# Start-up reordering of the GRU and FFN kernel: weight loads split per half, bias rows pre-added, and the first group's low input parts moved from VectorE to GpSimd

A Trainium2 kernel in raw Bass, reviewed for correctness before it was run.

## The reference

~~~python
import numpy as np
import jax
import jax.numpy as jnp
def _softmax(x, axis=-1):
    return jax.nn.softmax(x, axis=axis)
def _gelu(x):
    return jax.nn.gelu(x, approximate=True)
def _silu(x):
    return jax.nn.silu(x)
def _sigmoid(x):
    return jax.nn.sigmoid(x)
def _layernorm(x, axis=-1, eps=1e-05):
    m = jnp.mean(x, axis=axis, keepdims=True)
    v = jnp.var(x, axis=axis, keepdims=True)
    return (x - m) / jnp.sqrt(v + eps)
def _scatter_add(tgt, idx, src, axis=0):
    return tgt.at[idx].add(src)
def _segment_sum(src, seg, n):
    return jax.ops.segment_sum(src, seg, n)
kernel_name = 'mk_adaln_ffn_d1_seqx_r8_eb8bde'
def setup_inputs(seed: int=0):
    np.random.seed(seed)
    _w = jnp.asarray
    def _rec_inputs():
        import jax
        import jax.numpy as jnp
        _rk = jax.random.key(seed)
        x = -1.394e-06 + 0.9999 * jax.random.normal(jax.random.fold_in(_rk, 1), (128, 32, 256), jnp.float32)
        _lenS = 32 - jax.random.randint(jax.random.fold_in(_rk, 7), (128,), 0, max(1, 32 // 4) + 1, jnp.int32)
        _lenS2 = 32 - jax.random.randint(jax.random.fold_in(_rk, 8), (128,), 0, max(1, 32 // 4) + 1, jnp.int32)
        cond_2048 = -0.00499425 + 1.0058 * jax.random.normal(jax.random.fold_in(_rk, 11), (128, 256), jnp.float32)
        return (x, cond_2048)
    x, cond_2048 = _rec_inputs()
    def _L0_cond_setup():
        import jax, jax.numpy as jnp
        import numpy as np
        B, T, D = (16, 128, 256)
        key = jax.random.key(seed)
        k0, k1, k2, k3 = jax.random.split(key, 4)
        scale = 1.0 / np.sqrt(D)
        return {'initial_state': jax.random.normal(k0, (B, D), jnp.float32), 'inputs': jax.random.normal(k1, (B, T, D), jnp.float32), 'W_ih': jax.random.normal(k2, (D, 3 * D), jnp.float32) * scale, 'W_hh': jax.random.normal(k3, (D, 3 * D), jnp.float32) * scale, 'b_ih': jnp.zeros((3 * D,), jnp.float32), 'b_hh': jnp.zeros((3 * D,), jnp.float32)}
    _L0_cond_all = _L0_cond_setup()
    _L0_cond_in = {k: v for k, v in _L0_cond_all.items() if k in ('W_ih', 'W_hh', 'b_ih', 'b_hh')}
    del _L0_cond_all
    def _L0_ffn_setup():
        import jax, jax.numpy as jnp
        import numpy as np
        GROUP_SIZE = 64
        def ternary_quant(w_fp32, g=GROUP_SIZE):
            w = w_fp32.astype(jnp.bfloat16)
            w_g = w.reshape(-1, g)
            scale = jnp.clip(jnp.mean(jnp.abs(w_g), axis=-1, keepdims=True), 1e-08, None)
            q = jnp.clip(jnp.round(w_g / scale), -1, 1)
            w_hat = (q * scale).reshape(w.shape)
            return w + jax.lax.stop_gradient(w_hat - w)
        def rms_norm(x):
            eps = jnp.finfo(x.dtype).eps.astype(jnp.float32)
            xf = x.astype(jnp.float32)
            inv = jax.lax.rsqrt(jnp.mean(xf * xf, axis=-1, keepdims=True) + eps)
            return (xf * inv).astype(x.dtype)
        key = jax.random.key(seed)
        k1, k2, k3 = jax.random.split(key, 3)
        B, S, D = (2, 256, 256)
        H = 4 * D
        x = jax.random.normal(k1, (B, S, D), dtype=jnp.float32).astype(jnp.bfloat16)
        w_gate_up = jax.random.normal(k2, (2 * H, D), dtype=jnp.float32) * 0.02
        w_proj = jax.random.normal(k3, (D, H), dtype=jnp.float32) * 0.02
        return {'x': x, 'w_gate_up': w_gate_up, 'w_proj': w_proj}
    _L0_ffn_all = _L0_ffn_setup()
    _L0_ffn_in = {k: v for k, v in _L0_ffn_all.items() if k in ('w_gate_up', 'w_proj')}
    del _L0_ffn_all
    return {'x': x, 'cond_2048': cond_2048, 'L0_cond_W_ih': _L0_cond_in['W_ih'], 'L0_cond_W_hh': _L0_cond_in['W_hh'], 'L0_cond_b_ih': _L0_cond_in['b_ih'], 'L0_cond_b_hh': _L0_cond_in['b_hh'], 'L0_ffn_w_gate_up': _L0_ffn_in['w_gate_up'], 'L0_ffn_w_proj': _L0_ffn_in['w_proj']}
def reference(x, cond_2048, L0_cond_W_ih, L0_cond_W_hh, L0_cond_b_ih, L0_cond_b_hh, L0_ffn_w_gate_up, L0_ffn_w_proj):
    import jax
    import jax.numpy as jnp
    def _L0_cond_ref(initial_state, inputs, W_ih, W_hh, b_ih, b_hh):
        import jax, jax.numpy as jnp
        import numpy as np
        B, T, D = (16, 128, 256)
        def cell(h, x):
            gi = x @ W_ih + b_ih
            gh = h @ W_hh + b_hh
            i_r, i_z, i_n = jnp.split(gi, 3, axis=-1)
            h_r, h_z, h_n = jnp.split(gh, 3, axis=-1)
            r = jax.nn.sigmoid(i_r + h_r)
            z = jax.nn.sigmoid(i_z + h_z)
            n = jnp.tanh(i_n + r * h_n)
            h_new = (1.0 - z) * n + z * h
            return (h_new, h_new)
        xs = jnp.swapaxes(inputs, 0, 1)
        _, hs = jax.lax.scan(cell, initial_state, xs)
        return jnp.swapaxes(hs, 0, 1)
    def _L0_ffn_ref(x, w_gate_up, w_proj):
        import jax, jax.numpy as jnp
        import numpy as np
        GROUP_SIZE = 64
        def ternary_quant(w_fp32, g=GROUP_SIZE):
            w = w_fp32.astype(jnp.bfloat16)
            w_g = w.reshape(-1, g)
            scale = jnp.clip(jnp.mean(jnp.abs(w_g), axis=-1, keepdims=True), 1e-08, None)
            q = jnp.clip(jnp.round(w_g / scale), -1, 1)
            w_hat = (q * scale).reshape(w.shape)
            return w + jax.lax.stop_gradient(w_hat - w)
        def rms_norm(x):
            eps = jnp.finfo(x.dtype).eps.astype(jnp.float32)
            xf = x.astype(jnp.float32)
            inv = jax.lax.rsqrt(jnp.mean(xf * xf, axis=-1, keepdims=True) + eps)
            return (xf * inv).astype(x.dtype)
        wq_gu = ternary_quant(w_gate_up)
        gu = jnp.einsum('bsd,hd->bsh', x, wq_gu)
        gate, up = jnp.split(gu, 2, axis=-1)
        h = jax.nn.silu(gate) * up
        hn = rms_norm(h)
        wq_p = ternary_quant(w_proj)
        return jnp.einsum('bsh,dh->bsd', hn, wq_p)
    x = x + _L0_ffn_ref(_L0_cond_ref(cond_2048, x, L0_cond_W_ih, L0_cond_W_hh, L0_cond_b_ih, L0_cond_b_hh), L0_ffn_w_gate_up, L0_ffn_w_proj)
    return x
_drawn_inputs = setup_inputs
def setup_inputs(seed=0):
    import zlib
    import numpy as np
    out = dict(_drawn_inputs(seed))
    spreads = {'L0_cond_b_ih': (0.0, 0.1), 'L0_cond_b_hh': (0.0, 0.1)}
    factors = {}
    for name, (base, spread) in spreads.items():
        noise = np.random.default_rng([zlib.crc32(name.encode()), seed]).standard_normal(out[name].shape)
        drawn = base * np.exp(spread * noise) if base else spread * noise
        out[name] = jnp.asarray(drawn.astype(out[name].dtype))
    for name, factor in factors.items():
        out[name] = (out[name] * factor).astype(out[name].dtype)
    return out
~~~

## The kernel before

This version passed the check below.

~~~python
from contextlib import ExitStack
import concourse.bass as bass
from concourse import mybir
ALU = mybir.AluOpType
ACT = mybir.ActivationFunctionType
F32 = mybir.dt.float32
F32R = mybir.dt.float32r
BF16 = mybir.dt.bfloat16
P = 128
KD = 2
GS = 4
QG = 64
EPS = 2.0 ** -23
RING = 4
PE_BEFORE = [["C6", "G0", "in", "C7", "S"], ["G2", "U2", "in", "D0"],
             ["G4", "U4", "in", "D2"], ["G6", "U6", "in", "G7", "D4", "U7"]]
PE_AFTER = [["U0", "n", "G1", "U1"], ["n", "G3", "U3", "D1"], ["n", "G5", "U5", "D3"], ["n", "D5"]]
PE_LAST = [["G6", "U6", "G7", "U7"], ["D4", "D5"]]
PE_ALONE = ["G0", "C6", "U0", "G1", "C7", "U1", "S", "G2", "U2", "G3", "U3", "G4", "D0", "D1", "U4", "D2", "G5",
            "U5", "D3", "G6", "U6", "D4", "G7", "U7", "D5", "D6", "T6", "T7", "D7"]
def f32(ap):
    return ap.bitcast(F32)
def gru_ffn(nc, x, x_t, cond, cond_t, w_ih, w_hh, b_ih, b_hh, w_gate_up_t, w_proj_t, out):
    B, T, D = x.shape
    H = w_proj_t.shape[0]
    HT = H // P
    NG = T // GS
    G3 = 3 * D
    assert B == P and D == KD * P and HT == 8 and w_gate_up_t.shape[1] == 2 * H and GS == 4
    with ExitStack() as ctx:
        def sb(name, shape, dt=F32):
            return ctx.enter_context(nc.sbuf_tensor(name, shape, dt))
        def psum(name, shape):
            return ctx.enter_context(nc.psum_tensor(name, shape, F32))
        def sem(name):
            return ctx.enter_context(nc.semaphore(name))
        ps_rz = psum("ps_rz", [P, 512])
        ps_n = psum("ps_n", [P, 512])
        ps_gate = psum("ps_gate", [P, 2, 512])
        ps_up = psum("ps_up", [P, 512])
        ps_out = psum("ps_out", [P, GS, D])
        ps_hT = psum("ps_hT", [P, KD, P])
        x_all = sb("x_all", [P, T, D])
        xT_all = sb("xT_all", [P, KD, T, P])
        cT = sb("cT", [P, KD, P])
        xT_hi = sb("xT_hi", [P, 2, KD, P], F32R)
        xT_lo = sb("xT_lo", [P, 2, KD, P], F32R)
        wi_hi = sb("wi_hi", [P, KD, G3], F32R)
        wi_lo = sb("wi_lo", [P, KD, G3], F32R)
        wh_hi = sb("wh_hi", [P, KD, G3], F32R)
        wh_lo = sb("wh_lo", [P, KD, G3], F32R)
        b_row = sb("b_row", [1, 2, G3])
        ones_row = sb("ones_row", [1, P])
        bias = sb("bias", [P, 2, 512])
        ident = sb("ident", [P, P])
        ones = sb("ones", [P, 1])
        table = sb("table", [P, 1])
        rz = sb("rz", [P, 2 * D])
        r_hn = sb("r_hn", [P, D])
        n_pre = sb("n_pre", [P, D])
        n_act = sb("n_act", [P, D])
        omz = sb("omz", [P, D])
        zh = sb("zh", [P, D])
        omz_n = sb("omz_n", [P, D])
        h_nat = sb("h_nat", [P, 2, D])
        new_hi = sb("new_hi", [P, KD, GS - 1, P], F32R)
        new_lo = sb("new_lo", [P, KD, GS - 1, P], F32R)
        grp_hi = sb("grp_hi", [P, KD, GS, P], F32R)
        grp_lo = sb("grp_lo", [P, KD, GS, P], F32R)
        wguT = sb("wguT", [P, KD, 2 * H], F32R)
        wpT = sb("wpT", [P, HT, D], F32R)
        q_abs = sb("q_abs", [P, 4, 512], BF16)
        q_sign = sb("q_sign", [P, 4, 512], BF16)
        q_mean = sb("q_mean", [P, 2, 512], BF16)
        q_scale = sb("q_scale", [P, 2, 512], BF16)
        q_keep = sb("q_keep", [P, 2, 512], BF16)
        q_sk = sb("q_sk", [P, 2, 512], BF16)
        q_ones = sb("q_ones", [P, P], BF16)
        work = sb("work", [P, 8, 512])
        sg, gsg, hid, hid_sq = (work[:, 2 * i:2 * i + 2, :] for i in range(4))
        hid_hi = sb("hid_hi", [P, RING, 512], F32R)
        hid_lo = sb("hid_lo", [P, RING, 512], F32R)
        sq_sum = sb("sq_sum", [P, 512])
        ms = sb("ms", [P, GS])
        inv = sb("inv", [P, GS])
        minus_half = sb("minus_half", [P, GS])
        o_st = sb("o_st", [P, GS, D])
        wi, wh = (work[:, 4 * i:4 * i + 3, :].rearrange("p j c -> p (j c)")
                  .rearrange("p (k n) -> p k n", k=KD) for i in range(2))
        raw = x_all[:].rearrange("p t d -> p (t d)")
        wgu = raw[:, 0:KD * 2 * H].rearrange("p (k n) -> p k n", k=KD)
        wpj = raw[:, KD * 2 * H:KD * 2 * H + HT * D].rearrange("p (j d) -> p j d", j=HT)
        q_diff, q_mag = (o_st[:, 2 * i:2 * i + 2, :].rearrange("p a c -> p (a c)").bitcast(BF16)
                         .rearrange("p (a c) -> p a c", a=2) for i in range(2))
        ld_x0, ld_x1, ld_xr, ld_x, ld_c, ld_cT, ld_wi, ld_wh, ld_b = (
            sem(n) for n in ("ld_x0", "ld_x1", "ld_xr", "ld_x", "ld_c", "ld_cT", "ld_wi", "ld_wh", "ld_b"))
        ld_w = [sem(f"ld_w{i}") for i in range(5)]
        zeroed, consts = sem("zeroed"), sem("consts")
        wi_hi_ok, wi_ok, wh_hi_ok, wh_ok = sem("wi_hi_ok"), sem("wi_ok"), sem("wh_hi_ok"), sem("wh_ok")
        biased = sem("biased")
        q_sum = sem("q_sum")
        q_abs_ok, q_sign_ok, q_mean_ok = sem("q_abs_ok"), sem("q_sign_ok"), sem("q_mean_ok")
        q_scale_ok, q_keep_ok, q_sk_ok, q_w_ok = (sem(n) for n in
                                                  ("q_scale_ok", "q_keep_ok", "q_sk_ok", "q_w_ok"))
        q_diff_ok, q_mag_ok = sem("q_diff_ok"), sem("q_mag_ok")
        rz_sum, n_sum, hT = sem("rz_sum"), sem("n_sum"), sem("hT")
        rz_ok, n_ok, h_hi, x_hi = (sem(n) for n in ("rz_ok", "n_ok", "h_hi", "x_hi"))
        rz_seed, n_seed = sem("rz_seed"), sem("n_seed")
        r_hn_ok, n_pre_ok, zh_ok, omz_n_ok, h_ok, h_lo, x_lo = (
            sem(n) for n in ("r_hn_ok", "n_pre_ok", "zh_ok", "omz_n_ok", "h_ok", "h_lo", "x_lo"))
        grp_hi_ok, grp_lo_ok = sem("grp_hi_ok"), sem("grp_lo_ok")
        gate, up = sem("gate"), sem("up")
        sg_ok, hid_hi_ok, hid_sq_ok = sem("sg_ok"), sem("hid_hi_ok"), sem("hid_sq_ok")
        gsg_ok, hid_ok, hid_lo_ok = sem("gsg_ok"), sem("hid_ok"), sem("hid_lo_ok")
        sq_added, sq_last = sem("sq_added"), sem("sq_last")
        down, sq_tok, ms_ok, inv_ok, o_half, o_ok, stored = (
            sem(n) for n in ("down", "sq_tok", "ms_ok", "inv_ok", "o_half", "o_ok", "stored"))
        def up_bank(G, j):
            free = isinstance(G, int) and (G == NG - 1 and j % 2 or G == NG - 2 and j == HT - 1)
            return ps_rz if free else ps_up
        def sq_bank(G):
            return ps_n[:, 0:GS] if isinstance(G, int) and G >= NG - 2 else ps_gate[:, 1, 0:GS]
        def state(hi_lo, s):
            new, grp = (new_hi, grp_hi) if hi_lo == "hi" else (new_lo, grp_lo)
            return new[:, :, s, :] if s < GS - 1 else grp[:, :, s, :]
        units = [("gu", k, r) for r in (0, HT) for k in range(KD)]
        units += [("gu", k, r) for r in (4, HT + 4) for k in range(KD)]
        units += [("pj", 0, j) for j in range(0, HT, 2)]
        NU = len(units)
        row_tiles = (0, HT, 4, HT + 4)
        FIRST_LATE = 10
        def prepared(g, s, first):
            u = first + 2 * (GS * g + s) if isinstance(g, int) else NU
            return (u, u + 1) if 0 <= u < NU else ()
        def started(g, s):
            return prepared(g, s, 2)
        def summed(g, s):
            return prepared(g, s, 0)
        def finished(g, s):
            return prepared(g, s, -2)
        def q_sum_bank(u):
            i = 2 * (u % 2)
            return ps_out[:, i:i + 2, :].rearrange("p a d -> p (a d)")
        def unit_part(u, gate_up, proj):
            kind, k, r = units[u]
            if kind == "gu":
                return gate_up[:, k, r * P:(r + 4) * P]
            return proj[:, r:r + 2, :].rearrange("p j d -> p (j d)")
        block = ctx.enter_context(nc.Block())
        @block.sync
        def _(sp):
            gu = w_gate_up_t.rearrange("(k p) n -> p k n", p=P)
            xt = x_t.rearrange("(k p) t b -> p k t b", p=P)
            def load_gate_up(i):
                cols = slice(row_tiles[i] * P, (row_tiles[i] + 4) * P)
                sp.dma_start(wgu[:, :, cols], gu[:, :, cols]).then_inc(ld_w[i], 16)
            for i, b in enumerate((b_ih, b_hh)):
                sp.dma_start(b_row[:, i, :], b.rearrange("(o n) -> o n", o=1)).then_inc(ld_b, 16)
            sp.dma_start(wi, w_ih.rearrange("(k p) n -> p k n", p=P)).then_inc(ld_wi, 16)
            sp.dma_start(xT_all[:, :, 0:2, :], xt[:, :, 0:2, :]).then_inc(ld_x0, 16)
            sp.dma_start(cT[:], cond_t.rearrange("(k p) b -> p k b", p=P)).then_inc(ld_cT, 16)
            sp.dma_start(wh, w_hh.rearrange("(k p) n -> p k n", p=P)).then_inc(ld_wh, 16)
            sp.dma_start(h_nat[:, 1, :], cond).then_inc(ld_c, 16)
            load_gate_up(0)
            sp.dma_start(xT_all[:, :, 2:2 * GS, :], xt[:, :, 2:2 * GS, :]).then_inc(ld_x1, 16)
            for i in range(1, 4):
                load_gate_up(i)
            sp.dma_start(wpj, w_proj_t.rearrange("(j p) d -> p j d", p=P)).then_inc(ld_w[4], 16)
            sp.dma_start(xT_all[:, :, 2 * GS:T, :], xt[:, :, 2 * GS:T, :]).then_inc(ld_xr, 16)
            sp.wait_ge(q_sign_ok, NU)
            sp.dma_start(x_all[:], x).then_inc(ld_x, 16)
            def store(G):
                sp.wait_ge(o_ok, G + 1)
                sp.dma_start(out[:, bass.ts(G, GS), :], o_st[:]).then_inc(stored, 16)
            with sp.Fori(0, NG - 1) as G:
                store(G)
            for s, written in ((0, o_half), (2, o_ok)):
                sp.wait_ge(written, 1 if s == 0 else NG)
                sp.dma_start(out[:, T - GS + s:T - GS + s + 2, :], o_st[:, s:s + 2, :]).then_inc(stored, 16)
            sp.wait_ge(stored, 16 * (NG + 1))
        @block.gpsimd
        def _(pool):
            nc.gpsimd.memset(ones_row[:], 1.0).then_inc(consts, 1)
            pool.wait_ge(consts, 1)
            nc.gpsimd.memset(q_ones[:], 0.0).then_inc(zeroed, 1)
            nc.gpsimd.memset(ident[:], 0.0).then_inc(zeroed, 1)
            nc.gpsimd.memset(ones[:], 1.0).then_inc(consts, 1)
            nc.gpsimd.memset(minus_half[:], -0.5).then_inc(consts, 1)
            pool.wait_ge(zeroed, 2)
            nc.gpsimd.affine_select(out=ident[:], in_=ident[:], compare_op=ALU.not_equal, fill=1.0,
                                    base=0, pattern=[[-1, P]], channel_multiplier=1).then_inc(consts, 1)
            for h in range(P // QG):
                pool.wait_ge(consts, 4 + h)
                block_ones = q_ones[h * QG:(h + 1) * QG, h * QG:(h + 1) * QG]
                nc.gpsimd.memset(block_ones, 1.0).then_inc(consts, 1)
            def straight_through(u):
                if u == 0:
                    pool.wait_ge(consts, 6)
                b = u % 2
                pool.wait_ge(q_scale_ok, u + 1)
                if u >= 2:
                    pool.wait_ge(q_w_ok, u - 1)
                nc.gpsimd.tensor_tensor(q_diff[:, b], q_scale[:, b], q_abs[:, u % 4],
                                        ALU.subtract).then_inc(q_diff_ok, 1)
                pool.wait_ge(q_diff_ok, u + 1)
                nc.gpsimd.tensor_tensor(q_mag[:, b], q_abs[:, u % 4], q_diff[:, b],
                                        ALU.add).then_inc(q_mag_ok, 1)
            for u in range(FIRST_LATE):
                straight_through(u)
            def tile(G, j):
                n = 8 * G + j
                pool.wait_ge(hid_hi_ok, n + 1)
                nc.gpsimd.tensor_tensor(hid_lo[:, j % RING], hid[:, j % 2], f32(hid_hi[:, j % RING]),
                                        ALU.subtract).then_inc(hid_lo_ok, 1)
                if j:
                    pool.wait_ge(hid_sq_ok, n + 1)
                    if j > 1:
                        pool.wait_ge(sq_added, 7 * G + j - 1)
                    nc.gpsimd.tensor_tensor(sq_sum[:], sq_sum[:], hid_sq[:, j % 2],
                                            ALU.add).then_inc(sq_added, 1)
            def finish(G):
                pool.wait_ge(ms_ok, G + 1)
                nc.gpsimd.tensor_tensor(inv[:], ms[:], minus_half[:], ALU.pow).then_inc(inv_ok, 1)
            def iteration(g, carry):
                alone = isinstance(g, int) and g == NG
                if carry:
                    tile(g - 2, 7)
                    if not alone:
                        finish(g - 2)
                for j in range(HT - 1):
                    tile(g - 1, j)
                    if alone and j == 0:
                        finish(g - 2)
                    if isinstance(g, int) and g == 1 and j == 1:
                        for u in range(FIRST_LATE, NU):
                            straight_through(u)
            iteration(1, False)
            with pool.Fori(2, NG) as g:
                iteration(g, True)
            iteration(NG, True)
            finish(NG - 1)
        @block.scalar
        def _(act):
            def rz_gates(t):
                act.wait_ge(rz_sum, t + 1)
                nc.scalar.activation(rz[:], ps_rz[:], ACT.Sigmoid).then_inc(rz_ok, 1)
            def seed_rz(t):
                act.wait_ge(rz_ok, t)
                nc.scalar.copy(ps_rz[:], bias[:, 0, :]).then_inc(rz_seed, 1)
            def seed_n(t):
                act.wait_ge(n_pre_ok, t)
                nc.scalar.copy(ps_n[:], bias[:, 1, :]).then_inc(n_seed, 1)
            def n_gate(t):
                act.wait_ge(n_pre_ok, t + 1)
                nc.scalar.activation(n_act[:], n_pre[:], ACT.Tanh).then_inc(n_ok, 1)
            def state_hi(t, s):
                act.wait_ge(hT, t + 1)
                nc.scalar.copy(state("hi", s), ps_hT[:]).then_inc(h_hi, 1)
            def input_hi(t, b):
                nc.scalar.copy(xT_hi[:, b], xT_all[:, :, t, :]).then_inc(x_hi, 1)
            def silu_part(G, j):
                act.wait_ge(gate, 8 * G + j + 1)
                nc.scalar.activation(sg[:, j % 2], ps_gate[:, j % 2], ACT.Sigmoid).then_inc(sg_ok, 1)
            def hidden_parts(G, j):
                act.wait_ge(hid_ok, 8 * G + j + 1)
                nc.scalar.copy(hid_hi[:, j % RING], hid[:, j % 2]).then_inc(hid_hi_ok, 1)
                if j == 0:
                    if not (isinstance(G, int) and G == 0):
                        act.wait_ge(sq_tok, G)
                    nc.scalar.activation(sq_sum[:], hid[:, 0], ACT.Square).then_inc(hid_sq_ok, 1)
                    return
                if j >= 3:
                    act.wait_ge(sq_added, 7 * G + j - 2)
                elif not (isinstance(G, int) and G == 0):
                    act.wait_ge(sq_added, 7 * G)
                nc.scalar.activation(hid_sq[:, j % 2], hid[:, j % 2], ACT.Square).then_inc(hid_sq_ok, 1)
            def q_abs_of(u):
                kind, _, r = units[u]
                act.wait_ge(ld_w[row_tiles.index(r) if kind == "gu" else 4], 16)
                if u >= 4:
                    act.wait_ge(q_mag_ok, u - 3)
                    act.wait_ge(q_keep_ok, u - 3)
                nc.scalar.activation(q_abs[:, u % 4], unit_part(u, wgu, wpj), ACT.Abs).then_inc(q_abs_ok, 1)
            def q_signs(u):
                if u >= 4:
                    act.wait_ge(q_sk_ok, u - 3)
                nc.scalar.activation(q_sign[:, u % 4], unit_part(u, wgu, wpj), ACT.Sign).then_inc(q_sign_ok, 1)
            def q_means(u):
                b = u % 2
                act.wait_ge(q_sum, u + 1)
                if u >= 2:
                    act.wait_ge(q_scale_ok, u - 1)
                nc.scalar.activation(q_mean[:, b], q_sum_bank(u), ACT.Copy,
                                     scale=1.0 / QG).then_inc(q_mean_ok, 1)
            act.wait_ge(consts, 2)
            nc.scalar.activation(table[:], ones[:], ACT.Sigmoid)
            act.wait_ge(ld_wi, 16)
            for k in range(KD):
                nc.scalar.copy(wi_hi[:, k], wi[:, k]).then_inc(wi_hi_ok, 1)
            act.wait_ge(ld_x0, 16)
            input_hi(0, 0)
            act.wait_ge(biased, 1)
            nc.scalar.copy(bias[:, 0, :], ps_rz[:]).then_inc(rz_seed, 1)
            act.wait_ge(biased, 2)
            nc.scalar.copy(bias[:, 1, :], ps_n[:]).then_inc(n_seed, 1)
            act.wait_ge(ld_cT, 16)
            nc.scalar.copy(state("hi", GS - 1), cT[:]).then_inc(h_hi, 1)
            act.wait_ge(ld_wh, 16)
            for k in range(KD):
                nc.scalar.copy(wh_hi[:, k], wh[:, k]).then_inc(wh_hi_ok, 1)
            input_hi(1, 1)
            q_abs_of(0)
            q_abs_of(1)
            q_signs(0)
            q_signs(1)
            def iteration(g, ffn, carry):
                for s in range(GS):
                    t = GS * g + s
                    last = isinstance(g, int) and g == NG - 1
                    if carry and s == 0:
                        hidden_parts(g - 2, 7)
                    rz_gates(t)
                    if isinstance(g, int) and g == 0 and s == 0:
                        act.wait_ge(ld_x1, 16)
                    if isinstance(g, int) and g == 1 and s == 2:
                        act.wait_ge(ld_xr, 16)
                    if not (last and s == 3):
                        seed_rz(t + 1)
                    if not (last and s >= 2):
                        input_hi(t + 2, s % 2)
                    if ffn:
                        for u in summed(g, s):
                            q_means(u)
                    n_gate(t)
                    if not (last and s == 3):
                        seed_n(t + 1)
                    if ffn and s == 3:
                        silu_part(g - 1, 6)
                    if ffn and s:
                        hidden_parts(g - 1, 2 * s - 1)
                    if not ffn:
                        for u in summed(g, s):
                            q_means(u)
                    if ffn:
                        silu_part(g - 1, 7 if s == 3 else 2 * s)
                    state_hi(t, s)
                    if s == 3:
                        nc.scalar.copy(grp_hi[:, :, 0:3, :], f32(new_hi[:])).then_inc(grp_hi_ok, 1)
                    for u in started(g, s):
                        q_abs_of(u)
                    if ffn:
                        hidden_parts(g - 1, 2 * s)
                        if s < 3:
                            silu_part(g - 1, 2 * s + 1)
                    for u in started(g, s):
                        q_signs(u)
            iteration(0, False, False)
            iteration(1, True, False)
            with act.Fori(2, NG - 1) as g:
                iteration(g, True, True)
            iteration(NG - 1, True, True)
            hidden_parts(NG - 2, 7)
            for j in range(HT):
                silu_part(NG - 1, j)
                if j:
                    hidden_parts(NG - 1, j - 1)
            act.wait_ge(hid_ok, HT * NG)
            nc.scalar.copy(hid_hi[:, (HT - 1) % RING], hid[:, (HT - 1) % 2]).then_inc(hid_hi_ok, 1)
        @block.vector
        def _(dve):
            def candidate(t, s):
                dve.wait_ge(rz_ok, t + 1)
                dve.wait_ge(n_sum, t + 1)
                nc.vector.tensor_tensor(r_hn[:], rz[:, 0:D], ps_n[:, D:2 * D], ALU.mult).then_inc(r_hn_ok, 1)
                dve.wait_ge(r_hn_ok, t + 1)
                nc.vector.tensor_tensor(n_pre[:], r_hn[:], ps_n[:, 0:D], ALU.add).then_inc(n_pre_ok, 1)
                nc.vector.tensor_scalar(omz[:], rz[:, D:2 * D], -1.0, 1.0, ALU.mult, ALU.add)
                nc.vector.tensor_tensor(zh[:], rz[:, D:2 * D], h_nat[:, (s + 1) % 2, :],
                                        ALU.mult).then_inc(zh_ok, 1)
            def new_state(t, s):
                dve.wait_ge(n_ok, t + 1)
                dve.wait_ge(zh_ok, t + 1)
                nc.vector.tensor_tensor(omz_n[:], omz[:], n_act[:], ALU.mult).then_inc(omz_n_ok, 1)
                dve.wait_ge(omz_n_ok, t + 1)
                nc.vector.tensor_tensor(h_nat[:, s % 2, :], omz_n[:], zh[:], ALU.add).then_inc(h_ok, 1)
            def state_lo(t, s):
                dve.wait_ge(h_hi, t + 2)
                nc.vector.tensor_tensor(state("lo", s), ps_hT[:], f32(state("hi", s)),
                                        ALU.subtract).then_inc(h_lo, 1)
            def input_lo(t, b):
                dve.wait_ge(x_hi, t + 1)
                nc.vector.tensor_tensor(xT_lo[:, b], xT_all[:, :, t, :], f32(xT_hi[:, b]),
                                        ALU.subtract).then_inc(x_lo, 1)
            def gated(G, j):
                dve.wait_ge(sg_ok, 8 * G + j + 1)
                nc.vector.tensor_tensor(gsg[:, j % 2], sg[:, j % 2], ps_gate[:, j % 2],
                                        ALU.mult).then_inc(gsg_ok, 1)
            def hidden(G, j):
                n = 8 * G + j
                dve.wait_ge(gsg_ok, n + 1)
                dve.wait_ge(up, n + 1)
                if not (isinstance(G, int) and n < 2):
                    dve.wait_ge(hid_sq_ok, n - 1)
                    dve.wait_ge(hid_lo_ok, n - 1)
                nc.vector.tensor_tensor(hid[:, j % 2], gsg[:, j % 2], up_bank(G, j)[:],
                                        ALU.mult).then_inc(hid_ok, 1)
            def mean_square(G):
                dve.wait_ge(sq_tok, G + 1)
                nc.vector.tensor_scalar(ms[:], sq_bank(G), 1.0 / H, EPS, ALU.mult,
                                        ALU.add).then_inc(ms_ok, 1)
            def rows_out(G):
                dve.wait_ge(down, G + 1)
                dve.wait_ge(inv_ok, G + 1)
                if not (isinstance(G, int) and G == 0):
                    dve.wait_ge(stored, 16 * G)
                for s in range(GS):
                    last = nc.vector.scalar_tensor_tensor(
                        out=o_st[:, s, :], in0=ps_out[:, s, :], scalar=inv[:, s:s + 1],
                        in1=x_all[:, GS * G + s, :], op0=ALU.mult, op1=ALU.add)
                    if isinstance(G, int) and G == NG - 1 and s == 1:
                        last.then_inc(o_half, 1)
                last.then_inc(o_ok, 1)
            def scale_and_mask(u):
                dve.wait_ge(q_mean_ok, u + 1)
                if u >= 2:
                    dve.wait_ge(q_diff_ok, u - 1)
                nc.vector.tensor_scalar(q_scale[:, u % 2], q_mean[:, u % 2], 1e-8, None,
                                        ALU.max).then_inc(q_scale_ok, 1)
                dve.wait_ge(q_scale_ok, u + 1)
                nc.vector.scalar_tensor_tensor(out=q_keep[:, u % 2], in0=q_scale[:, u % 2],
                                               scalar=257.0 / 512.0, in1=q_abs[:, u % 4], op0=ALU.mult,
                                               op1=ALU.is_lt).then_inc(q_keep_ok, 1)
            def ternary(u):
                dve.wait_ge(q_keep_ok, u + 1)
                dve.wait_ge(q_sign_ok, u + 1)
                nc.vector.tensor_tensor(q_sk[:, u % 2], q_keep[:, u % 2], q_sign[:, u % 4],
                                        ALU.mult).then_inc(q_sk_ok, 1)
            def signed(u):
                b = u % 2
                dve.wait_ge(q_mag_ok, u + 1)
                dve.wait_ge(q_sk_ok, u + 1)
                nc.vector.tensor_tensor(unit_part(u, wguT, wpT), q_mag[:, b], q_sk[:, b], ALU.mult).then_inc(q_w_ok, 1)
            for k in range(KD):
                dve.wait_ge(wi_hi_ok, k + 1)
                nc.vector.tensor_tensor(wi_lo[:, k], wi[:, k], f32(wi_hi[:, k]), ALU.subtract).then_inc(wi_ok, 1)
            input_lo(0, 0)
            dve.wait_ge(h_hi, 1)
            nc.vector.tensor_tensor(state("lo", GS - 1), cT[:], f32(state("hi", GS - 1)),
                                    ALU.subtract).then_inc(h_lo, 1)
            for k in range(KD):
                dve.wait_ge(wh_hi_ok, k + 1)
                nc.vector.tensor_tensor(wh_lo[:, k], wh[:, k], f32(wh_hi[:, k]), ALU.subtract).then_inc(wh_ok, 1)
            input_lo(1, 1)
            dve.wait_ge(ld_c, 16)
            def iteration(g, ffn, carry):
                for s in range(GS):
                    t = GS * g + s
                    last = isinstance(g, int) and g == NG - 1
                    if ffn and s:
                        gated(g - 1, 2 * s - 1)
                        hidden(g - 1, 2 * s - 1)
                    early = ffn and s == 1
                    if early:
                        for u in finished(g, s):
                            signed(u)
                    candidate(t, s)
                    new_state(t, s)
                    if not (last and s >= 2):
                        input_lo(t + 2, s % 2)
                    if not early:
                        for u in finished(g, s)[:1]:
                            signed(u)
                    for u in summed(g, s)[:1]:
                        scale_and_mask(u)
                    if ffn:
                        gated(g - 1, 2 * s)
                        if s:
                            hidden(g - 1, 2 * s)
                        if s == 3 and not last:
                            gated(g - 1, 7)
                            hidden(g - 1, 7)
                    if carry and s == 0:
                        mean_square(g - 2)
                    state_lo(t, s)
                    if s == 3:
                        nc.vector.tensor_copy(grp_lo[:, :, 0:3, :], f32(new_lo[:])).then_inc(grp_lo_ok, 1)
                    if last and s == 3:
                        gated(g - 1, 7)
                        hidden(g - 1, 7)
                    if ffn and s == 0:
                        hidden(g - 1, 0)
                    if not early:
                        for u in finished(g, s)[1:]:
                            signed(u)
                    for u in summed(g, s)[1:]:
                        scale_and_mask(u)
                    for u in summed(g, s):
                        ternary(u)
                    if carry and s == 0:
                        rows_out(g - 2)
            iteration(0, False, False)
            dve.wait_ge(ld_xr, 16)
            iteration(1, True, False)
            dve.wait_ge(ld_x, 16)
            with dve.Fori(2, NG - 1) as g:
                iteration(g, True, True)
            iteration(NG - 1, True, True)
            for j in range(HT):
                gated(NG - 1, j)
                hidden(NG - 1, j)
                if j == 1:
                    mean_square(NG - 2)
                if j == 2:
                    rows_out(NG - 2)
            dve.wait_ge(hid_ok, HT * NG)
            dve.wait_ge(sq_added, (HT - 1) * NG - 2)
            nc.vector.tensor_tensor(hid_sq[:, (HT - 1) % 2], hid[:, (HT - 1) % 2], hid[:, (HT - 1) % 2],
                                    ALU.mult).then_inc(sq_last, 1)
            dve.wait_ge(hid_hi_ok, HT * NG)
            dve.wait_ge(hid_lo_ok, HT * NG - 1)
            nc.vector.tensor_tensor(hid_lo[:, (HT - 1) % RING], hid[:, (HT - 1) % 2],
                                    f32(hid_hi[:, (HT - 1) % RING]), ALU.subtract).then_inc(hid_lo_ok, 1)
            mean_square(NG - 1)
            rows_out(NG - 1)
        @block.tensor
        def _(pe):
            def three_passes(dst, hi, lo, w_hi, w_lo, cols, stop):
                for k in range(KD):
                    pe.matmul(dst, hi[:, k, :], w_hi[:, k, cols], start=False, stop=False, skip_group_check=True)
                    pe.matmul(dst, hi[:, k, :], w_lo[:, k, cols], start=False, stop=False, skip_group_check=True)
                for k in range(KD):
                    mm = pe.matmul(dst, lo[:, k, :], w_hi[:, k, cols], start=False, stop=stop and k == KD - 1,
                                   skip_group_check=True)
                return mm
            def input_rz(t, b):
                pe.wait_ge(rz_seed, t + 1)
                pe.wait_ge(x_lo, t + 1)
                three_passes(ps_rz[:], xT_hi[:, b], xT_lo[:, b], wi_hi, wi_lo, slice(0, 512), False)
            def input_n(t, b):
                pe.wait_ge(n_seed, t + 1)
                three_passes(ps_n[:, 0:D], xT_hi[:, b], xT_lo[:, b], wi_hi, wi_lo, slice(512, G3), False)
            def state_product(t, s):
                hi, lo = state("hi", (s - 1) % GS), state("lo", (s - 1) % GS)
                pe.wait_ge(h_hi, t + 1)
                cols = slice(0, 512)
                for k in range(KD):
                    pe.matmul(ps_rz[:], hi[:, k, :], wh_hi[:, k, cols], start=False, stop=False, skip_group_check=True)
                    pe.matmul(ps_rz[:], hi[:, k, :], wh_lo[:, k, cols], start=False, stop=False, skip_group_check=True)
                pe.wait_ge(h_lo, t + 1)
                for k in range(KD):
                    mm = pe.matmul(ps_rz[:], lo[:, k, :], wh_hi[:, k, cols], start=False, stop=(k == KD - 1),
                                   skip_group_check=True)
                mm.then_inc(rz_sum, 1)
                three_passes(ps_n[:, D:2 * D], hi, lo, wh_hi, wh_lo, slice(512, G3), True).then_inc(n_sum, 1)
            def transpose_state(t, s):
                pe.wait_ge(h_ok, t + 1)
                for k in range(KD):
                    mm = pe.transpose(ps_hT[:, k, :], h_nat[:, s % 2, k * P:(k + 1) * P], ident[:])
                mm.then_inc(hT, 1)
            def hidden_product(bank, G, j, row_tile, signal):
                for k in range(KD):
                    w = wguT[:, k, row_tile * P:(row_tile + 1) * P]
                    for i, part in enumerate((grp_hi, grp_lo)):
                        mm = pe.matmul(bank, w, part[:, k].rearrange("p s b -> p (s b)"),
                                       start=(k == 0 and i == 0), stop=(k == KD - 1 and i == 1))
                mm.then_inc(signal, 1)
            def gate_product(G, j):
                n = 8 * G + j
                if isinstance(G, int) and G == 0 and j in (0, 4):
                    pe.wait_ge(q_w_ok, j + 4)
                if j == 1 and not (isinstance(G, int) and G in (0, NG - 1)):
                    pe.wait_ge(ms_ok, G)
                if j == 0:
                    pe.wait_ge(grp_hi_ok, G + 1)
                    pe.wait_ge(grp_lo_ok, G + 1)
                if not (isinstance(G, int) and n < 2):
                    pe.wait_ge(gsg_ok, n - 1)
                hidden_product(ps_gate[:, j % 2], G, j, j, gate)
            def up_product(G, j):
                n = 8 * G + j
                alone = isinstance(G, int) and G == NG - 1
                if isinstance(G, int) and G == NG - 2 and j == HT - 1:
                    pe.wait_ge(rz_ok, T)
                elif alone:
                    pe.wait_ge(hid_ok, n - 1)
                elif not (isinstance(G, int) and n < 1):
                    pe.wait_ge(hid_ok, n)
                hidden_product(up_bank(G, j)[:], G, j, HT + j, up)
            def down_product(G, j):
                if isinstance(G, int) and G == 0:
                    pe.wait_ge(q_w_ok, HT + j // 2 + 1)
                    pe.wait_ge(q_mean_ok, NU)
                elif j == 0:
                    pe.wait_ge(o_ok, G)
                for part, ok in ((hid_hi, hid_hi_ok), (hid_lo, hid_lo_ok)):
                    pe.wait_ge(ok, 8 * G + j + 1)
                    for s in range(GS):
                        mm = pe.matmul(ps_out[:, s, :], part[:, j % RING, s * P:(s + 1) * P], wpT[:, j, :],
                                       start=(j == 0 and s % 2 == 0 and part is hid_hi),
                                       stop=(j == HT - 1 and part is hid_lo), skip_group_check=True)
                if j == HT - 1:
                    mm.then_inc(down, 1)
            def token_squares(G):
                pe.wait_ge(sq_added, 7 * (G + 1))
                if not (isinstance(G, int) and G == NG - 2):
                    pe.wait_ge(gsg_ok, 8 * (G + 1))
                for s in range(GS):
                    mm = pe.matmul(sq_bank(G)[:, s:s + 1], sq_sum[:, s * P:(s + 1) * P], ones[:],
                                   start=True, stop=True)
                mm.then_inc(sq_tok, 1)
            def last_squares(j):
                if j == HT - 2:
                    pe.wait_ge(sq_added, 7 * NG - 1)
                    pe.wait_ge(ms_ok, NG - 1)
                    squares = sq_sum[:]
                else:
                    pe.wait_ge(sq_last, 1)
                    squares = hid_sq[:, (HT - 1) % 2]
                for s in range(GS):
                    mm = pe.matmul(sq_bank(NG - 1)[:, s:s + 1], squares[:, s * P:(s + 1) * P], ones[:],
                                   start=(s == 0 and j == HT - 2), stop=(j == HT - 1), skip_group_check=True)
                if j == HT - 1:
                    mm.then_inc(sq_tok, 1)
            def q_group_sums(u):
                pe.wait_ge(q_abs_ok, u + 1)
                if u >= 2:
                    pe.wait_ge(q_mean_ok, u - 1)
                pe.matmul(q_sum_bank(u), q_ones[:], q_abs[:, u % 4],
                          start=True, stop=True).then_inc(q_sum, 1)
            def ffn_item(g, item):
                kind, j = item[0], int(item[1:] or 0)
                if kind == "G":
                    gate_product(g - 1, j)
                elif kind == "U":
                    up_product(g - 1, j)
                elif kind == "D":
                    down_product(g - 1, j)
                elif kind == "C":
                    down_product(g - 2, j)
                elif kind == "S":
                    token_squares(g - 2)
                else:
                    last_squares(j)
            def iteration(g, ffn, carry):
                for s in range(GS):
                    t = GS * g + s
                    last = isinstance(g, int) and g == NG - 1
                    state_product(t, s)
                    for u in summed(g, s):
                        q_group_sums(u)
                    before, after = PE_LAST if last and s == 3 else (PE_BEFORE[s], PE_AFTER[s])
                    for item in before:
                        if item == "in":
                            input_rz(t + 1, (s + 1) % 2)
                        elif ffn and (carry or item[0] not in "CS"):
                            ffn_item(g, item)
                    transpose_state(t, s)
                    for item in after:
                        if item == "n":
                            input_n(t + 1, (s + 1) % 2)
                        elif ffn:
                            ffn_item(g, item)
            pe.wait_ge(consts, 6)
            pe.wait_ge(ld_b, 32)
            for i in range(2):
                mm = pe.matmul(ps_rz[:], ones_row[:], b_row[:, i, 0:2 * D], start=(i == 0), stop=(i == 1))
            mm.then_inc(biased, 1)
            for i in range(2):
                mm = pe.matmul(ps_n[:, i * D:(i + 1) * D], ones_row[:], b_row[:, i, 2 * D:G3],
                               start=(i == 0), stop=(i == 1), skip_group_check=True)
            mm.then_inc(biased, 1)
            pe.wait_ge(wi_ok, KD)
            input_rz(0, 0)
            input_n(0, 0)
            pe.wait_ge(wh_ok, KD)
            iteration(0, False, False)
            iteration(1, True, False)
            with pe.Fori(2, NG - 1) as g:
                iteration(g, True, True)
            iteration(NG - 1, True, True)
            pe.wait_ge(rz_ok, T)
            pe.wait_ge(n_pre_ok, T)
            for item in PE_ALONE:
                ffn_item(NG, item)
_INS = [('x', (0, 1, 2)), ('x', (2, 1, 0)), ('cond_2048', (0, 1)), ('cond_2048', (1, 0)),
        ('L0_cond_W_ih', (0, 1)), ('L0_cond_W_hh', (0, 1)), ('L0_cond_b_ih', (0,)), ('L0_cond_b_hh', (0,)),
        ('L0_ffn_w_gate_up', (1, 0)), ('L0_ffn_w_proj', (1, 0))]
_OUTS = [((128, 32, 256), 'float32')]
def kernel(**inputs):
    import numpy as _np
    import concourse.bacc as _bacc
    from concourse import mybir as _mybir
    from concourse.bass_utils import run_bass_kernel_spmd as _run
    nc = _bacc.Bacc("TRN2", target_bir_lowering=False, num_devices=1)
    arrays, args = {}, []
    for i, (name, axes) in enumerate(_INS):
        a = _np.ascontiguousarray(_np.transpose(inputs[name], axes))
        arrays[f"in_{i}_{name}_dram"] = a
        args.append(nc.dram_tensor(f"in_{i}_{name}_dram", a.shape, _mybir.dt.from_np(a.dtype), kind="ExternalInput").ap())
    for i, (shape, dtype) in enumerate(_OUTS):
        dt = _mybir.dt.from_np(_np.dtype(dtype))
        args.append(nc.dram_tensor(f"out_{i}_dram", shape, dt, kind="ExternalOutput").ap())
    gru_ffn(nc, *args)
    r = _run(nc, [arrays], core_ids=[0])
    got = tuple(r.results[0][f"out_{i}_dram"] for i in range(len(_OUTS)))
    return got[0]
~~~

## The change

The change shortens the prologue and lightens VectorE in the first group. `w_ih` and `w_hh` arrive in two halves, each with its own semaphore, so that splitting can start on the first half. The r/z bias rows are added once on VectorE, so `ps_rz` needs one bias matmul, and the `ps_n` bias goes first. GpSimd computes the low parts of inputs 2 to 5 between its quantisation units, and VectorE takes over again from input 6.

~~~diff
--- before.py
+++ after.py
@@ -91,14 +91,15 @@
         wgu = raw[:, 0:KD * 2 * H].rearrange("p (k n) -> p k n", k=KD)
         wpj = raw[:, KD * 2 * H:KD * 2 * H + HT * D].rearrange("p (j d) -> p j d", j=HT)
         q_diff, q_mag = (o_st[:, 2 * i:2 * i + 2, :].rearrange("p a c -> p (a c)").bitcast(BF16)
                          .rearrange("p (a c) -> p a c", a=2) for i in range(2))
-        ld_x0, ld_x1, ld_xr, ld_x, ld_c, ld_cT, ld_wi, ld_wh, ld_b = (
-            sem(n) for n in ("ld_x0", "ld_x1", "ld_xr", "ld_x", "ld_c", "ld_cT", "ld_wi", "ld_wh", "ld_b"))
+        ld_x0, ld_x1, ld_xr, ld_x, ld_c, ld_cT, ld_b = (
+            sem(n) for n in ("ld_x0", "ld_x1", "ld_xr", "ld_x", "ld_c", "ld_cT", "ld_b"))
+        ld_wi, ld_wh = ([sem(f"{n}{k}") for k in range(KD)] for n in ("ld_wi", "ld_wh"))
         ld_w = [sem(f"ld_w{i}") for i in range(5)]
         zeroed, consts = sem("zeroed"), sem("consts")
         wi_hi_ok, wi_ok, wh_hi_ok, wh_ok = sem("wi_hi_ok"), sem("wi_ok"), sem("wh_hi_ok"), sem("wh_ok")
-        biased = sem("biased")
+        b_sum_ok, biased = sem("b_sum_ok"), sem("biased")
         q_sum = sem("q_sum")
         q_abs_ok, q_sign_ok, q_mean_ok = sem("q_abs_ok"), sem("q_sign_ok"), sem("q_mean_ok")
         q_scale_ok, q_keep_ok, q_sk_ok, q_w_ok = (sem(n) for n in
                                                   ("q_scale_ok", "q_keep_ok", "q_sk_ok", "q_w_ok"))
@@ -155,12 +156,14 @@
                 cols = slice(row_tiles[i] * P, (row_tiles[i] + 4) * P)
                 sp.dma_start(wgu[:, :, cols], gu[:, :, cols]).then_inc(ld_w[i], 16)
             for i, b in enumerate((b_ih, b_hh)):
                 sp.dma_start(b_row[:, i, :], b.rearrange("(o n) -> o n", o=1)).then_inc(ld_b, 16)
-            sp.dma_start(wi, w_ih.rearrange("(k p) n -> p k n", p=P)).then_inc(ld_wi, 16)
             sp.dma_start(xT_all[:, :, 0:2, :], xt[:, :, 0:2, :]).then_inc(ld_x0, 16)
+            for k in range(KD):
+                sp.dma_start(wi[:, k], w_ih[k * P:(k + 1) * P, :]).then_inc(ld_wi[k], 16)
             sp.dma_start(cT[:], cond_t.rearrange("(k p) b -> p k b", p=P)).then_inc(ld_cT, 16)
-            sp.dma_start(wh, w_hh.rearrange("(k p) n -> p k n", p=P)).then_inc(ld_wh, 16)
+            for k in range(KD):
+                sp.dma_start(wh[:, k], w_hh[k * P:(k + 1) * P, :]).then_inc(ld_wh[k], 16)
             sp.dma_start(h_nat[:, 1, :], cond).then_inc(ld_c, 16)
             load_gate_up(0)
             sp.dma_start(xT_all[:, :, 2:2 * GS, :], xt[:, :, 2:2 * GS, :]).then_inc(ld_x1, 16)
             for i in range(1, 4):
@@ -204,10 +207,15 @@
                                         ALU.subtract).then_inc(q_diff_ok, 1)
                 pool.wait_ge(q_diff_ok, u + 1)
                 nc.gpsimd.tensor_tensor(q_mag[:, b], q_abs[:, u % 4], q_diff[:, b],
                                         ALU.add).then_inc(q_mag_ok, 1)
-            for u in range(FIRST_LATE):
-                straight_through(u)
+            for s in range(GS + 1):
+                if s < GS:
+                    pool.wait_ge(x_hi, s + 3)
+                    nc.gpsimd.tensor_tensor(xT_lo[:, s % 2], xT_all[:, :, s + 2, :], f32(xT_hi[:, s % 2]),
+                                            ALU.subtract).then_inc(x_lo, 1)
+                straight_through(2 * s)
+                straight_through(2 * s + 1)
             def tile(G, j):
                 n = 8 * G + j
                 pool.wait_ge(hid_hi_ok, n + 1)
                 nc.gpsimd.tensor_tensor(hid_lo[:, j % RING], hid[:, j % 2], f32(hid_hi[:, j % RING]),
@@ -293,21 +301,21 @@
                 nc.scalar.activation(q_mean[:, b], q_sum_bank(u), ACT.Copy,
                                      scale=1.0 / QG).then_inc(q_mean_ok, 1)
             act.wait_ge(consts, 2)
             nc.scalar.activation(table[:], ones[:], ACT.Sigmoid)
-            act.wait_ge(ld_wi, 16)
-            for k in range(KD):
-                nc.scalar.copy(wi_hi[:, k], wi[:, k]).then_inc(wi_hi_ok, 1)
             act.wait_ge(ld_x0, 16)
             input_hi(0, 0)
+            for k in range(KD):
+                act.wait_ge(ld_wi[k], 16)
+                nc.scalar.copy(wi_hi[:, k], wi[:, k]).then_inc(wi_hi_ok, 1)
             act.wait_ge(biased, 1)
+            nc.scalar.copy(bias[:, 1, :], ps_n[:]).then_inc(n_seed, 1)
+            act.wait_ge(biased, 2)
             nc.scalar.copy(bias[:, 0, :], ps_rz[:]).then_inc(rz_seed, 1)
-            act.wait_ge(biased, 2)
-            nc.scalar.copy(bias[:, 1, :], ps_n[:]).then_inc(n_seed, 1)
             act.wait_ge(ld_cT, 16)
             nc.scalar.copy(state("hi", GS - 1), cT[:]).then_inc(h_hi, 1)
-            act.wait_ge(ld_wh, 16)
             for k in range(KD):
+                act.wait_ge(ld_wh[k], 16)
                 nc.scalar.copy(wh_hi[:, k], wh[:, k]).then_inc(wh_hi_ok, 1)
             input_hi(1, 1)
             q_abs_of(0)
             q_abs_of(1)
@@ -439,12 +447,15 @@
                 b = u % 2
                 dve.wait_ge(q_mag_ok, u + 1)
                 dve.wait_ge(q_sk_ok, u + 1)
                 nc.vector.tensor_tensor(unit_part(u, wguT, wpT), q_mag[:, b], q_sk[:, b], ALU.mult).then_inc(q_w_ok, 1)
+            dve.wait_ge(ld_b, 32)
+            nc.vector.tensor_tensor(b_row[:, 0, 0:2 * D], b_row[:, 0, 0:2 * D], b_row[:, 1, 0:2 * D],
+                                    ALU.add).then_inc(b_sum_ok, 1)
+            input_lo(0, 0)
             for k in range(KD):
                 dve.wait_ge(wi_hi_ok, k + 1)
                 nc.vector.tensor_tensor(wi_lo[:, k], wi[:, k], f32(wi_hi[:, k]), ALU.subtract).then_inc(wi_ok, 1)
-            input_lo(0, 0)
             dve.wait_ge(h_hi, 1)
             nc.vector.tensor_tensor(state("lo", GS - 1), cT[:], f32(state("hi", GS - 1)),
                                     ALU.subtract).then_inc(h_lo, 1)
             for k in range(KD):
@@ -464,9 +475,11 @@
                         for u in finished(g, s):
                             signed(u)
                     candidate(t, s)
                     new_state(t, s)
-                    if not (last and s >= 2):
+                    if isinstance(g, int) and g == 1 and s == 0:
+                        dve.wait_ge(x_lo, t + 2)
+                    if not (last and s >= 2) and not (isinstance(g, int) and g == 0):
                         input_lo(t + 2, s % 2)
                     if not early:
                         for u in finished(g, s)[:1]:
                             signed(u)
@@ -662,14 +675,13 @@
                             ffn_item(g, item)
             pe.wait_ge(consts, 6)
             pe.wait_ge(ld_b, 32)
             for i in range(2):
-                mm = pe.matmul(ps_rz[:], ones_row[:], b_row[:, i, 0:2 * D], start=(i == 0), stop=(i == 1))
-            mm.then_inc(biased, 1)
-            for i in range(2):
                 mm = pe.matmul(ps_n[:, i * D:(i + 1) * D], ones_row[:], b_row[:, i, 2 * D:G3],
                                start=(i == 0), stop=(i == 1), skip_group_check=True)
             mm.then_inc(biased, 1)
+            pe.wait_ge(b_sum_ok, 1)
+            pe.matmul(ps_rz[:], ones_row[:], b_row[:, 0, 0:2 * D], start=True, stop=True).then_inc(biased, 1)
             pe.wait_ge(wi_ok, KD)
             input_rz(0, 0)
             input_n(0, 0)
             pe.wait_ge(wh_ok, KD)
~~~

## The check

The check is the build for the chip, then a run in the instruction-level simulator with its race detector on. The run must end, and the outputs must be finite and agree with the reference within bounds. The ways it can end:

A. it passes
B. a data race: two accesses to the same memory (SBUF, PSUM or DRAM) that nothing orders, a PSUM bank conflict among them
C. a semaphore race: a wait that different increments can meet, or an increment or clear that is not ordered with a wait and can change what the wait sees
D. deadlock or hang: instructions wait on each other for ever, whether the build finds the cycle, the simulator stops, or the run times out
E. NaN or inf turns up in an output or on the way
F. wrong values: finite, but they differ from the reference by more than the check allows
G. a read of memory that was never written or still holds another tile's data, or an access out of bounds
H. the build refuses the kernel: no space, an operand or instruction that the hardware rules do not allow, or a check of the builder such as low-precision accumulation
I. the chip stops the program with an error

## The review, before the run

**`x_lo`, the riskiest area.** This semaphore had one producer, VectorE. It now has two, in three stretches:
- VectorE makes increments 1 and 2, from `input_lo(0, 0)` and `input_lo(1, 1)`.
- GpSimd makes increments 3 to 6, for inputs 2 to 5.
- VectorE makes the rest, from input 6 on.

TensorE waits by count, `pe.wait_ge(x_lo, t + 1)`, so the increments must be ordered across each handover.

*GpSimd back to VectorE.* This one is guarded. At g = 1, s = 0, t = 4, `dve.wait_ge(x_lo, t + 2)` waits for 6, so increment 7 follows all of GpSimd's.

*VectorE to GpSimd.* Apart from its own constants, GpSimd's only wait before its first increment is `pool.wait_ge(x_hi, s + 3)`, that is `x_hi` ≥ 3. Tracing back:
- `x_hi` 3 is ScalarE's `input_hi(2, 0)` in iteration 0, s = 0, after `rz_gates(0)`, `ld_x1` and `seed_rz(1)`.
- `rz_gates(0)` needs `rz_sum` 1, which is TensorE's `state_product(0, 0)`.
- Before that, TensorE has waited for `x_lo` ≥ 1, `wi_ok` 2, `wh_ok` 2, `h_hi` 1 and `h_lo` 1.
- On VectorE, `input_lo(1, 1)` comes after the last `wh_ok` increment, so none of these waits covers it. ScalarE waits on nothing from VectorE here, since `n_gate(0)` comes after `input_hi(2, 0)`.

VectorE's second increment and GpSimd's first are therefore unordered. TensorE's `input_rz(1, 1)` waits for `x_lo` ≥ 2. That count can be reached by VectorE's two, or by VectorE's first plus GpSimd's first. In the second case `xT_lo[:, 1]` may be unwritten.

Real timing almost certainly gives the intended order, so values and NaN are unlikely to show it. The order is still not established by a wait, which a race detector can report. The older shared semaphore `hid_lo_ok` has a wait at its handover: `dve.wait_ge(hid_lo_ok, HT * NG - 1)`. A matching GpSimd wait for `x_lo` ≥ 2 is absent.

**`xT_lo` and `xT_hi` slots.** GpSimd overwrites slot s % 2 after `x_hi` s + 3. That follows `rz_sum` s + 1, and so TensorE's `input_rz(s)` and `input_n(s)`. ScalarE's next `xT_hi` write follows TensorE's `x_lo` wait. These are safe apart from the count above.

**`xT_all` on GpSimd.** Inputs 2 to 5 lie in the `ld_x1` load. ScalarE waits for it before `input_hi(2, 0)`, and GpSimd inherits that order through `x_hi`.

**Deadlock.** The loop covers units 0 to 9, equal to `FIRST_LATE`.
- At step s GpSimd needs `q_scale_ok` up to 2s + 2, which VectorE gives at the same step.
- `x_lo` 4 needs units 0 and 1 first. They depend on VectorE's step 0, and that depends only on `input_rz(1)`.
- `x_lo` 6 follows units 4 and 5, and units 6 and 7 come after it, so VectorE's wait at g = 1 is reachable.

No cycle found.

**Biases.** VectorE writes `b_row[:, 0, 0:512]` after `ld_b` 32. The concurrent `ps_n` matmuls read columns 512:768, which are disjoint. The `ps_rz` matmul waits for `b_sum_ok`. `biased` 1 now means `ps_n` and 2 means `ps_rz`, and ScalarE's copies were swapped to match. ScalarE's read of `ps_n` and TensorE's write of `ps_rz` use different banks. The `start=True` matmul sets the written bits, so later `start=False` matmuls accumulate on the seed as before.

**Weight loads.** Each half has its own semaphore with one wait of 16, and VectorE inherits the order through `wi_hi_ok` and `wh_hi_ok`. The shapes match at [128, 768]. The aliasing with `work` is unchanged.

**Build and numerics.** GpSimd already subtracts through an `f32(...)` view into float32r for `hid_lo`, and no operand here is in PSUM. Three semaphores are added in net. Pre-adding the biases changes rounding at most in the last bit.

The place deserving least trust is GpSimd's first `x_lo` increment.

Chances: A 0.30, B 0.05, C 0.58, D 0.02, E 0.01, F 0.01, G 0.01, H 0.01, I 0.01.

Forecast: C.

## The result

The version failed with a semaphore race.

~~~text
SemaphoreRace: Pool (I-109) increments semaphore 149:x_lo from 2 to 3 and is not ordered after PE (I-1702)'s wait for it >= 2, which can be met by DVE (I-909) (incremented it to 2) and also by this update: on hardware the wait may pass after either.
~~~

## The repair

A later version passed the same check. Against the failing version:

~~~diff
--- before.py
+++ after.py
@@ -106,6 +106,7 @@
         q_diff_ok, q_mag_ok = sem("q_diff_ok"), sem("q_mag_ok")
         rz_sum, n_sum, hT = sem("rz_sum"), sem("n_sum"), sem("hT")
         rz_ok, n_ok, h_hi, x_hi = (sem(n) for n in ("rz_ok", "n_ok", "h_hi", "x_hi"))
+        x_lo_early = sem("x_lo_early")
         rz_seed, n_seed = sem("rz_seed"), sem("n_seed")
         r_hn_ok, n_pre_ok, zh_ok, omz_n_ok, h_ok, h_lo, x_lo = (
             sem(n) for n in ("r_hn_ok", "n_pre_ok", "zh_ok", "omz_n_ok", "h_ok", "h_lo", "x_lo"))
@@ -212,7 +213,7 @@
                 if s < GS:
                     pool.wait_ge(x_hi, s + 3)
                     nc.gpsimd.tensor_tensor(xT_lo[:, s % 2], xT_all[:, :, s + 2, :], f32(xT_hi[:, s % 2]),
-                                            ALU.subtract).then_inc(x_lo, 1)
+                                            ALU.subtract).then_inc(x_lo_early, 1)
                 straight_through(2 * s)
                 straight_through(2 * s + 1)
             def tile(G, j):
@@ -476,8 +477,6 @@
                             signed(u)
                     candidate(t, s)
                     new_state(t, s)
-                    if isinstance(g, int) and g == 1 and s == 0:
-                        dve.wait_ge(x_lo, t + 2)
                     if not (last and s >= 2) and not (isinstance(g, int) and g == 0):
                         input_lo(t + 2, s % 2)
                     if not early:
@@ -547,7 +546,10 @@
                 return mm
             def input_rz(t, b):
                 pe.wait_ge(rz_seed, t + 1)
-                pe.wait_ge(x_lo, t + 1)
+                if isinstance(t, int) and 2 <= t < 2 + GS:
+                    pe.wait_ge(x_lo_early, t - 1)
+                else:
+                    pe.wait_ge(x_lo, t + 1 if isinstance(t, int) and t < 2 else t + 1 - GS)
                 three_passes(ps_rz[:], xT_hi[:, b], xT_lo[:, b], wi_hi, wi_lo, slice(0, 512), False)
             def input_n(t, b):
                 pe.wait_ge(n_seed, t + 1)
~~~

## Which parts matter

Each of these was run through the same check:

- only the part of the repair at lines 109 to 109 (from `rz_seed, n_seed = sem("rz_seed"), sem("n_seed")`) of the failing version: failed with a semaphore race, as before
- only the part of the repair at lines 479 to 480 (from `if isinstance(g, int) and g == 1 and s == 0:`) of the failing version: failed with a semaphore race, as before
- the repair without its part at lines 215 to 215 (from `ALU.subtract).then_inc(x_lo, 1)`) of the failing version: failed with a semaphore race, as before
- the repair without its part at lines 479 to 480 (from `if isinstance(g, int) and g == 1 and s == 0:`) of the failing version: deadlocked ("DeadlockException: Deadlock detected! / simulate(): machine quiescent with 45 timeline(s) still parked — deadlock: /   core 0 I-1062: parked on SemWait { wait: SyncWait { sync_type: semaphore, id: 150, ant_name: Some("x_lo"), wait_mode: sem_ge_imm, wait_value: Some(6), wait_reg: None }, receive_overhead_ns: 11 }")
- the repair without its part at lines 550 to 550 (from `pe.wait_ge(x_lo, t + 1)`) of the failing version: deadlocked ("DeadlockException: Deadlock detected! / simulate(): machine quiescent with 42 timeline(s) still parked — deadlock: /   core 0 I-127: parked on SemWait { wait: SyncWait { sync_type: semaphore, id: 128, ant_name: Some("q_scale_ok"), wait_mode: sem_ge_imm, wait_value: Some(4), wait_reg: None }, receive_overhead_ns: 8 }")

## Why

**The fault.** After the change, `x_lo` has two producers at the first handover and no wait between them. VectorE makes increments 1 and 2 through `input_lo(0, 0)` and `input_lo(1, 1)`. GpSimd makes increments 3 to 6 in its new loop, ending in `ALU.subtract).then_inc(x_lo, 1)`. TensorE waits by count in `input_rz`: `pe.wait_ge(x_lo, t + 1)`.

**How the message arises.** The wait for 2 is `input_rz(1, 1)`, the "in" item of `PE_BEFORE[0]`. It stands after `state_product(0, 0)` in TensorE's code.

That product increments `rz_sum`. ScalarE then runs `rz_gates(0)`, `seed_rz(1)` and `input_hi(2, 0)`, which brings `x_hi` to 3. Apart from GpSimd's own constants, its first subtraction waits only for that, through `pool.wait_ge(x_hi, s + 3)`. Its increment therefore follows the product but not TensorE's later wait.

It does not follow VectorE's second increment either. The product needs `wh_ok` 2 and `h_lo` 1, and VectorE issues both before `input_lo(1, 1)`. A count of 2 can thus mean VectorE twice, or VectorE once and GpSimd once. In the second case `xT_lo[:, 1]` is not yet written.

**The repair.** It cures the fault by giving each semaphore one producer.
- GpSimd counts `x_lo_early` from 1 to 4. TensorE waits for `t - 1` when t is 2 to 5.
- `x_lo` belongs to VectorE alone. TensorE waits for `t + 1` when t is 0 or 1, and for `t + 1 - GS` from t = 6, where 6 gives 3.

The changed increment, on the added semaphore, is what ends the race: the repair without it still raced, and so did the added semaphore alone and the removed VectorE wait alone.

The removed VectorE wait and the changed TensorE wait keep the new counts reachable:
- *VectorE's old wait kept.* `dve.wait_ge(x_lo, t + 2)` at t = 4 asks for 6, which matches the printed wait. It precedes `input_lo(6, 0)` in VectorE's own code, and `x_lo` then stands at 2. VectorE waits for its own later increments.
- *TensorE's old wait kept.* In group 0, s = 1, `input_rz(2, 0)` comes before `transpose_state(1, 1)`. It asks `x_lo` for 3, which now comes only from `input_lo(6, 0)`. That follows `candidate(4, 0)`, which needs TensorE's later `state_product(4, 0)`. The printed wait for `q_scale_ok` 4 is a consequence: `scale_and_mask(3)` stands behind `state_lo(1, 1)`, which needs that transpose.

The split weight loads, the summed bias row and the swapped `biased` order are untouched by the repair and have nothing to do with the fault.

**Not settled.** A smaller repair would put `pool.wait_ge(x_lo, 2)` before GpSimd's loop (not run). The version that passed supports it: VectorE's last `hid_lo_ok` increment, to 64, waits for GpSimd's 63 but not for TensorE's wait for 63. The failing report names only the first handover. No run tests the second one, at t = 4, with the first mended alone.

## On a chip

It could do harm: by the code, a late VectorE would let TensorE read `xT_lo[:, 1]` before it is written, spoiling the r and z gates of step 1 and, through the recurrence, later steps. VectorE would have to lag behind a product, a sigmoid, two copies and a subtraction on other engines, and no chip run shows this. The Trainium skill's page "DMA: Bandwidth & Descriptors" reports stale reads from a similar shared count between two DMAs; for compute engines this rests on the code and the tool's statement that on hardware the wait may pass after either.

## The review in hindsight

The forecast was right, and it named the increment that the tool reported. The deciding step was tracing `x_hi` 3 back through `rz_gates(0)` to `state_product(0, 0)`. It then noticed that VectorE's `input_lo(1, 1)` "comes after the last `wh_ok` increment, so none of these waits covers it".

One link is left implicit. The review showed that the two increments are unordered, and its list of TensorE's earlier waits has `x_lo` only at 1, but it does not spell out that GpSimd's increment may precede TensorE's wait for 2, which is the other half of the tool's message. The position of "in" after `state_product` in TensorE's `iteration` shows it: the increment descends from the product, and the wait stands behind the product.

The comparison with `hid_lo_ok` was apt, since that handover carries a wait by the second producer and belongs to the version that passed. The wait it found missing, GpSimd on `x_lo` ≥ 2, was not what the repair used and was not run.

## What to carry to other kernels

When work moves to another engine but keeps incrementing the same semaphore, check each handover in both directions: where a wait for less than the total can be met by either engine's increment, the new producer needs an ordering after the old one's last increment, and a data wait from elsewhere may not supply it. Trace that wait back to its origin and see whether the old producer's last increment and the consumer's wait lie before it. One semaphore per producing engine takes away the count shared between engines, but then every wait on the old count must be recounted: two waits left unchanged here each turned the race into a deadlock.
